# A change to a kernel

A Trainium2 kernel in Tile for eight cores. Each change is traced through the code before it is run; then its result is given, and at the end why.

## The inputs

From the reference program:

~~~python
kernel_name = 'mk_prb_d1_jaxref_r4_a6d52a'
~~~

The reference program's inputs, by name, type and shape, before any split over the cores:

~~~text
L0_attn_x: bfloat16 [1, 4096, 256]
L0_attn_Wq: bfloat16 [256, 256]
L0_attn_bq: bfloat16 [256]
L0_attn_Wk: bfloat16 [256, 256]
L0_attn_bk: bfloat16 [256]
L0_attn_Wv: bfloat16 [256, 256]
L0_attn_bv: bfloat16 [256]
L0_attn_Wo: bfloat16 [256, 256]
L0_attn_bo: bfloat16 [256]
L0_attn_gamma: bfloat16 [256]
L0_attn_beta: bfloat16 [256]
L0_attn_W1: bfloat16 [256, 1024]
L0_attn_b1: bfloat16 [1024]
L0_attn_W2: bfloat16 [1024, 256]
L0_attn_b2: bfloat16 [256]
L0_ffn_gate_w: bfloat16 [8, 256]
L0_ffn_gate_b: bfloat16 [8]
L0_ffn_up_w: bfloat16 [8, 816, 256]
L0_ffn_up_b: bfloat16 [8, 816]
L0_ffn_gp_w: bfloat16 [8, 816, 256]
L0_ffn_gp_b: bfloat16 [8, 816]
L0_ffn_down_w: bfloat16 [8, 256, 816]
L0_ffn_down_b: bfloat16 [8, 256]
~~~

## The kernel

This version passes the check below.

~~~python
import concourse.bass as bass
from concourse import mybir
from concourse.dve_ops import TENSOR_MUL_SAT, TENSOR_TENSOR_REDUCE_ADD_MIN
FP = mybir.dt.float32
BF = mybir.dt.bfloat16
I32 = mybir.dt.int32
I16 = mybir.dt.int16
U32 = mybir.dt.uint32
ACT = mybir.ActivationFunctionType
ALU = mybir.AluOpType
AX = mybir.AxisListType
ENG = mybir.EngineType
NEG = -1e30
BIG = 3.0e38
def input_shard_spec():
    return {}
def kernel(tc, ins, outs):
    nc = tc.nc
    x = ins["L0_attn_x"][0]
    out = outs[0][0]
    D, T, E, F, FF = 256, 512, 8, 816, 1024
    scale = 32.0 ** -0.5
    why = "the core index is in range(8)"
    with tc.sbuf_pool(name="const", bufs=1) as cp, \
         tc.sbuf_pool(name="work", bufs=2) as wp, \
         tc.psum_pool(name="psS", bufs=2) as psS, \
         tc.psum_pool(name="psA", bufs=2) as psA, \
         tc.psum_pool(name="psM", bufs=4) as psM:
        def ps(pool=psM):
            return pool.tile([128, 512], FP, name="mm", tag="mm")
        def psb(pool=psM):
            return pool.tile([128, 1024], BF, name="mmb", tag="mm")
        ident = cp.tile([128, 128], BF, name="ident")
        nc.gpsimd.memset(ident[:], 0.0)
        nc.gpsimd.affine_select(out=ident[:], in_=ident[:], compare_op=ALU.not_equal, fill=1.0,
                                base=0, pattern=[[-1, 128]], channel_multiplier=1)
        mhalf = cp.tile([128, 8], FP, name="mhalf")
        nc.gpsimd.memset(mhalf[:], -0.5)
        pid_s = nc.sync.partition_id()
        own = cp.tile([128, 4, D], BF, name="x_own")
        halo = cp.tile([128, D], BF, name="x_halo")
        lstart = nc.s_assert_within(pid_s * T - (pid_s > 0) * 64, 0, 4032, skip_runtime_bounds_check_because=why)
        rstart = nc.s_assert_within(pid_s * T + T - (pid_s > 6) * 64, 0, 4032, skip_runtime_bounds_check_because=why)
        nc.sync.dma_start(out=own[:], in_=x[bass.ds(pid_s * T, T), :].rearrange("(t p) d -> p t d", p=128))
        nc.sync.dma_start(out=halo[0:64, :], in_=x[bass.ds(lstart, 64), :])
        nc.sync.dma_start(out=halo[64:128, :], in_=x[bass.ds(rstart, 64), :])
        W = {}
        def load_w(n):
            W[n] = cp.tile([128, 2, D], BF, name=n)
            nc.sync.dma_start(out=W[n][:], in_=ins["L0_attn_" + n][:, :].rearrange("(k p) n -> p k n", p=128))
        for n in ("Wk", "Wq", "Wv"):
            load_w(n)
        w1 = cp.tile([128, 2, FF], BF, name="w1")
        w2 = cp.tile([128, 8, D], BF, name="w2")
        two = "(a b) -> a b"
        RQ, RK, RV, RGW, NA = 0, 2, 4, 6, 22
        rowa = cp.tile([NA, 128], BF, name="rowa")
        for at, n, src in ((RGW, 16, ins["L0_ffn_gate_w"][:, :].rearrange("e (k b) -> (e k) b", b=128)),
                           (RK, 2, ins["L0_attn_bk"][:].rearrange(two, b=128)),
                           (RQ, 2, ins["L0_attn_bq"][:].rearrange(two, b=128)),
                           (RV, 2, ins["L0_attn_bv"][:].rearrange(two, b=128))):
            nc.scalar.dma_start(out=rowa[at:at + n, :], in_=src)
        gbb = cp.tile([128, 1, E], BF, name="gbb")
        nc.scalar.dma_start(out=gbb[:, 0, :], in_=ins["L0_ffn_gate_b"][None, :].broadcast_to([128, E]))
        gT, uT, dT = [], [], []
        dL = cp.tile([128, E, D], BF, name="dL")
        for e in range(E):
            g = cp.tile([128, 2, F], BF, name=f"gT{e}")
            u = cp.tile([128, 2, F], BF, name=f"uT{e}")
            d = cp.tile([128, 6, D], BF, name=f"dT{e}")
            nc.sync.dma_start_transpose(out=g[:], in_=ins["L0_ffn_gp_w"][e])
            nc.sync.dma_start_transpose(out=u[:], in_=ins["L0_ffn_up_w"][e])
            if e == 0:
                load_w("Wo")
                nc.sync.dma_start_transpose(out=dL[:].rearrange("p e d -> p (e d)").rearrange("p (o n) -> p o n", o=1),
                                            in_=ins["L0_ffn_down_w"][:, :, 688:816].rearrange("e d f -> (e d) f"))
            nc.sync.dma_start_transpose(out=d[:], in_=ins["L0_ffn_down_w"][e][:, 0:768])
            gT.append(g); uT.append(u); dT.append(d)
            if e == 1:
                nc.sync.dma_start(out=w1[:], in_=ins["L0_attn_W1"][:, :].rearrange("(k p) n -> p k n", p=128))
                nc.sync.dma_start(out=w2[:], in_=ins["L0_attn_W2"][:, :].rearrange("(k p) n -> p k n", p=128))
        wq, wk, wv, wo = W["Wq"], W["Wk"], W["Wv"], W["Wo"]
        def down_w(e, m, k):
            return dT[e][:, m, k * 128:(k + 1) * 128] if m < 6 else dL[:, e, k * 128:(k + 1) * 128]
        ones = cp.tile([128, 128], BF, name="ones")
        nc.vector.memset(ones[:], 1.0)
        zero = cp.tile([128, 128], BF, name="zero")
        nc.vector.memset(zero[:], 0.0)
        tri = cp.tile([128, 128], BF, name="tri")
        nc.vector.memset(tri[:], 1.0)
        masks = cp.tile([128, 3, 256], BF, name="masks")
        nc.vector.memset(masks[:], 0.0)
        tab = cp.tile([128, 9, 64], BF, name="tab")
        nc.vector.memset(tab[:], 0.0)
        nc.vector.memset(tab[:, 0, :], NEG)
        nc.vector.memset(tab[:, 8, :], NEG)
        pid_v = nc.gpsimd.partition_id()
        for i in range(3):
            nc.gpsimd.affine_select(out=masks[:, i, :], in_=masks[:, i, :], compare_op=ALU.is_ge, fill=NEG,
                                    base=0, pattern=[[1, 256]], channel_multiplier=-1)
            nc.gpsimd.affine_select(out=masks[:, i, :], in_=masks[:, i, :], compare_op=ALU.is_ge, fill=NEG,
                                    base=128, pattern=[[-1, 256]], channel_multiplier=1)
            if i == 0:
                nc.gpsimd.tensor_tensor(out=masks[:, 0, 0:64], in0=masks[:, 0, 0:64],
                                        in1=tab[:, bass.ds(pid_v, 1), :], op=ALU.add)
        def ln_stats(src, n, nm):
            st = wp.tile([128, n, 6], FP, name="st" + nm)
            mv = wp.tile([128, n, 2], FP, name="mv" + nm)
            for i in range(n):
                nc.vector.bn_stats(out=st[:, i, :], in_=src(i))
            for i in range(n):
                nc.vector.bn_aggr(out=mv[:, i, :], in_=st[:, i, :])
            rs = wp.tile([128, n], FP, name="rs" + nm)
            nc.gpsimd.tensor_scalar(rs[:], mv[:, :, 1], 1e-5, None, ALU.add)
            nc.gpsimd.tensor_tensor(out=rs[:], in0=rs[:], in1=mhalf[:, 0:n], op=ALU.pow)
            return mv, rs
        with tc.high_priority():
            mv, rs = ln_stats(lambda i: own[:, i, :] if i < 4 else halo[:], 5, "1")
        xn = cp.tile([128, 5, D], BF, name="xn")
        for i in (4, 0, 1, 2, 3):
            src = own[:, i, :] if i < 4 else halo[:]
            nc.vector.tensor_scalar(xn[:, i, :], src, mv[:, i, 0:1], rs[:, i:i + 1], ALU.subtract, ALU.mult)
        nc.gpsimd.tensor_tensor(out=masks[:, 2, 192:256], in0=masks[:, 2, 192:256],
                                in1=tab[:, bass.ds(pid_v + 1, 1), :], op=ALU.add)
        nc.gpsimd.affine_select(out=tri[:], in_=tri[:], compare_op=ALU.is_ge, fill=0.0,
                                base=0, pattern=[[1, 128]], channel_multiplier=-1)
        iota8 = cp.tile([128, 1, E], FP, name="iota8")
        nc.gpsimd.iota(iota8[:], pattern=[[0, 1], [1, E]], base=0, channel_multiplier=0, allow_small_or_imprecise_dtypes=True)
        iotap = cp.tile([128, 1], FP, name="iotap")
        nc.gpsimd.iota(iotap[:], pattern=[[0, 1]], base=0, channel_multiplier=1, allow_small_or_imprecise_dtypes=True)
        iota = cp.tile([128, 1024], I16, name="iota")
        nc.gpsimd.iota(iota[:], pattern=[[1, 1024]], base=0, channel_multiplier=0)
        xT = cp.tile([128, 2, 512], BF, name="xT")
        for k in range(2):
            p = psb(psA)
            for t in range(4):
                nc.tensor.transpose(p[:, t * 128:(t + 1) * 128], own[:, t, k * 128:(k + 1) * 128], ident[:])
            nc.scalar.copy(xT[:, k, :], p[:, 0:512])
        cola = cp.tile([128, NA], FP, name="cola")
        colab = cp.tile([128, NA], BF, name="colab")
        p = psb(psA)
        nc.tensor.transpose(p[:, 0:NA], rowa[:], ident[0:NA, 0:NA])
        nc.vector.tensor_copy(cola[:], p[:, 0:NA])
        nc.vector.tensor_copy(colab[:], p[:, 0:NA])
        qb = cp.tile([128, 2], FP, name="qb")
        nc.vector.tensor_scalar(qb[:], cola[:, RQ:RQ + 2], scale, None, ALU.mult)
        gwT = colab[:, RGW:RGW + 16].rearrange("p (e k) -> p k e", k=2)
        pgate = ps(psA)
        for t in range(4):
            for k in range(2):
                nc.tensor.matmul(pgate[:, t * E:(t + 1) * E], xT[:, k, t * 128:(t + 1) * 128], gwT[:, k, :],
                                 start=k == 0, stop=k == 1)
        for k in range(2):
            nc.tensor.matmul(pgate[:, 32:40], ones[:], gwT[:, k, :], start=k == 0, stop=k == 1)
        xnT = cp.tile([128, 2, 640], BF, name="xnT")
        for k in range(2):
            p = psb()
            for t in range(4):
                nc.tensor.transpose(p[:, t * 128:(t + 1) * 128], xn[:, t, k * 128:(k + 1) * 128], ident[:])
            nc.tensor.transpose(p[:, 512:640], xn[:, 4, k * 128:(k + 1) * 128], ident[:])
            if k == 0:
                nc.vector.tensor_copy(xnT[:, k, 64:576], p[:, 0:512])
                nc.vector.tensor_copy(xnT[:, k, 0:64], p[:, 512:576])
                nc.vector.tensor_copy(xnT[:, k, 576:640], p[:, 576:640])
            else:
                nc.scalar.copy(xnT[:, k, 64:576], p[:, 0:512])
                nc.scalar.copy(xnT[:, k, 0:64], p[:, 512:576])
                nc.scalar.copy(xnT[:, k, 576:640], p[:, 576:640])
        qT = cp.tile([128, 2, 512], BF, name="qT")
        kT = cp.tile([128, 2, 640], BF, name="kT")
        for m in range(2):
            p = ps()
            for k in range(2):
                nc.tensor.matmul(p[:], wk[:, k, m * 128:(m + 1) * 128], xnT[:, k, 0:512], start=k == 0, stop=k == 1)
            nc.scalar.activation(kT[:, m, 0:512], p[:], ACT.Identity, bias=cola[:, RK + m:RK + m + 1])
            p = ps()
            for k in range(2):
                nc.tensor.matmul(p[:], wq[:, k, m * 128:(m + 1) * 128], xnT[:, k, 64:576], start=k == 0, stop=k == 1)
            nc.scalar.activation(qT[:, m, :], p[:], ACT.Identity, bias=qb[:, m:m + 1], scale=scale)
        v = cp.tile([128, 5, 8, 33], BF, name="v")
        nc.vector.memset(v[:, :, :, 32:33], 1.0)
        def late_keys():
            p = ps(psA)
            for m in range(2):
                for k in range(2):
                    nc.tensor.matmul(p[:, m * 128:(m + 1) * 128], wk[:, k, m * 128:(m + 1) * 128], xnT[:, k, 512:640],
                                     start=k == 0, stop=k == 1)
            for m in range(2):
                nc.scalar.activation(kT[:, m, 512:640], p[:, m * 128:(m + 1) * 128], ACT.Identity, bias=cola[:, RK + m:RK + m + 1])
        def values(j):
            p = ps(psA)
            for k in range(2):
                nc.tensor.matmul(p[:, 0:D], xnT[:, k, j * 128:(j + 1) * 128], wv[:, k, :], start=k == 0, stop=k == 1)
            nc.scalar.copy(v[:, j, :, 0:32], p[:, 0:D].rearrange("p (h d) -> p h d", h=8))
        lg = cp.tile([128, 4, E], FP, name="lg")
        G = cp.tile([128, 1, E], FP, name="G")
        nc.vector.tensor_copy(G[:, 0, :], pgate[:, 32:40])
        nc.vector.tensor_tensor(out=lg[:], in0=G[:].broadcast_to([128, 4, E]), in1=mv[:, 0:4, 0:1].broadcast_to([128, 4, E]), op=ALU.mult)
        nc.vector.tensor_tensor(out=lg[:], in0=pgate[:, 0:32].rearrange("p (t e) -> p t e", t=4), in1=lg[:], op=ALU.subtract)
        rs3 = rs[:].rearrange("p (t o) -> p t o", o=1)[:, 0:4, :]
        nc.vector.tensor_tensor(out=lg[:], in0=lg[:], in1=rs3.broadcast_to([128, 4, E]), op=ALU.mult)
        nc.vector.tensor_tensor(out=lg[:], in0=lg[:], in1=gbb[:].broadcast_to([128, 4, E]), op=ALU.add)
        top = cp.tile([128, 4, 8], FP, name="top")
        idx = cp.tile([128, 4, 8], U32, name="idx")
        for t in range(4):
            nc.vector.max(out=top[:, t, :], in_=lg[:, t, :])
        for t in range(4):
            nc.vector.max_index(idx[:, t, :], top[:, t, :], lg[:, t, :])
        idf = cp.tile([128, 4, 2], FP, name="idf")
        nc.vector.tensor_copy(idf[:], idx[:, :, 0:2])
        M = cp.tile([128, 2, 4, E], FP, name="M")
        L = cp.tile([128, 2, 4, E], FP, name="L")
        i8 = iota8[:].broadcast_to([128, 4, E])
        for r in range(2):
            ir = idf[:, :, r:r + 1].broadcast_to([128, 4, E])
            nc.vector.tensor_tensor(out=M[:, r], in0=i8, in1=ir, op=ALU.is_equal)
            nc.vector.tensor_tensor(out=L[:, r], in0=i8, in1=ir, op=ALU.is_gt)
        sel = cp.tile([128, 2, 4, E], BF, name="sel")
        nc.vector.tensor_tensor(out=sel[:, 0], in0=M[:, 0], in1=M[:, 1], op=ALU.add)
        nc.vector.tensor_tensor(out=sel[:, 1], in0=L[:, 0], in1=L[:, 1], op=ALU.add)
        p = ps(psA)
        pos_ps = p[:, 0:32].rearrange("p (t e) -> p t e", t=4)
        nc.tensor.matmul(p[:, 0:32], tri[:], sel[:, 0].rearrange("p t e -> p (t e)"), start=True, stop=False, skip_group_check=True)
        for s in range(1, 4):
            nc.tensor.matmul(p[:, s * E:32], ones[:], sel[:, 0, 0:4 - s].rearrange("p t e -> p (t e)"),
                             start=False, stop=s == 3, skip_group_check=True)
        p2 = ps(psA)
        for r in range(2):
            for t in range(4):
                nc.tensor.matmul(p2[:, r * E:(r + 1) * E], ones[:], sel[:, r, t, :], start=t == 0, stop=t == 3)
        cnt = cp.tile([128, 2, E], I32, name="cnt")
        nc.vector.tensor_scalar(cnt[:, 0, :], p2[:, 0:E], 1.0, None, ALU.max)
        nc.vector.tensor_copy(cnt[:, 1, :], p2[:, E:2 * E])
        pos = cp.tile([128, 4, E], FP, name="pos")
        posl = cp.tile([128, 4, E], FP, name="posl")
        nc.vector.tensor_copy(pos[:], pos_ps)
        nc.vector.tensor_tensor(out=posl[:], in0=pos[:], in1=sel[:, 0], op=ALU.mult)
        nc.vector.tensor_scalar(posl[:], posl[:], -1.0, None, ALU.add)
        offb = p2[:, E:2 * E].rearrange("p (o e) -> p o e", o=1).broadcast_to([128, 4, E])
        nc.vector.tensor_tensor(out=pos[:], in0=offb, in1=pos[:], op=ALU.add)
        RG, RB, R1, RD, RGP, NB = 0, 2, 4, 12, 28, 84
        rowb = cp.tile([NB, 128], BF, name="rowb")
        ubr = cp.tile([128, F], BF, name="ubr")
        nc.vector.memset(ubr[:], 0.0)
        gpb = ins["L0_ffn_gp_b"]
        nc.gpsimd.dma_start(out=ubr[0:E, :], in_=ins["L0_ffn_up_b"][:, :])
        for at, n, src in ((RGP, 48, gpb[:, 0:768].rearrange("e (m b) -> e m b", b=128)),
                           (RGP + 48, 8, gpb[:, 688:816]),
                           (RD, 16, ins["L0_ffn_down_b"][:, :].rearrange("e (k b) -> (e k) b", b=128)),
                           (R1, 8, ins["L0_attn_b1"][:].rearrange(two, b=128)),
                           (RG, 2, ins["L0_attn_gamma"][:].rearrange(two, b=128)),
                           (RB, 2, ins["L0_attn_beta"][:].rearrange(two, b=128))):
            nc.gpsimd.dma_start(out=rowb[at:at + n, :], in_=src)
        bc = cp.tile([128, 4, D], BF, name="bc")
        for i, n in ((3, "bo"), (1, "beta"), (2, "b2"), (0, "gamma")):
            nc.gpsimd.dma_start(out=bc[:, i, :], in_=ins["L0_attn_" + n][None, :].broadcast_to([128, D]))
        yT = []
        for e in range(2):
            yT.append(cp.tile([128, 2, 512], BF, name=f"yT{e}"))
            nc.vector.memset(yT[e][:], 0.0)
        yT = [yT[e % 2] for e in range(E)]
        colb = cp.tile([128, NB], FP, name="colb")
        p = psb(psA)
        nc.tensor.transpose(p[:, 0:NB], rowb[:], ident[0:NB, 0:NB])
        nc.vector.tensor_copy(colb[:], p[:, 0:NB])
        def col(r):
            return colb[:, r:r + 1]
        nc.vector.memset(dL[0:80, :, :], 0.0)
        hints = "an expert gets at most one slot per token"
        offs = {}
        def extents(e):
            offs[e] = nc.values_load(cnt[0:1, 1, e:e + 1], engines=[ENG.Pool], min_val=0, max_val=1024,
                                     skip_runtime_bounds_check_because=hints)
            for eng, et in ((nc.tensor, ENG.PE), (nc.scalar, ENG.Activation), (nc.vector, ENG.DVE)):
                n = nc.values_load(cnt[0:1, 0, e:e + 1], engines=[et], min_val=1, max_val=512,
                                   skip_runtime_bounds_check_because=hints)
                eng.move_shape([eng.shape_register(e)], [[(1, n)]])
                if et == ENG.PE:
                    eng.move_shape([eng.shape_register(8 + e)], [[(0, n)]])
                if et == ENG.Activation:
                    eng.move_shape([eng.shape_register(8 + e)], [[(1, n), (512, 7)]])
        def pe(ap, e):
            return ap.shape_from_register(nc.tensor.shape_register(e))
        def ac(ap, e):
            return ap.shape_from_register(nc.scalar.shape_register(e))
        def dv(ap, e):
            return ap.shape_from_register(nc.vector.shape_register(e))
        xres = cp.tile([128, 4, D], FP, name="xres")
        bow = cp.tile([128, 1, D], FP, name="bow")
        bowr = cp.tile([128, D], BF, name="bowr")
        nc.vector.memset(bowr[:], 0.0)
        pair = cp.tile([128, 128], BF, name="pair")
        nc.vector.memset(pair[:], 0.0)
        nc.vector.memset(pair[0:1, :], 1.0)
        nc.vector.memset(pair[32:33, :], 1.0)
        def residuals():
            p = ps(psA)
            for k in range(2):
                nc.tensor.matmul(p[:, 0:D], colab[:, RV + k:RV + k + 1].broadcast_to([128, 128]), wo[:, k, :], start=k == 0, stop=k == 1)
            nc.vector.tensor_tensor(out=bow[0:64, 0, :], in0=p[0:64, 0:D], in1=bc[0:64, 3, :], op=ALU.add)
            nc.vector.tensor_copy(bowr[0:1, :], bow[0:1, 0, :])
            nc.vector.tensor_copy(bowr[32:33, :], bow[32:33, 0, :])
            nc.vector.tensor_tensor(out=bowr[32:33, :], in0=bow[32:33, 0, :], in1=bowr[32:33, :], op=ALU.subtract)
            nc.gpsimd.tensor_tensor(out=bc[:, 2, :], in0=bc[:, 2, :], in1=bc[:, 1, :], op=ALU.add)
            for t in range(4):
                nc.gpsimd.tensor_tensor(out=xres[:, t, :], in0=own[:, t, :], in1=bc[:, 2, :], op=ALU.add)
        z = cp.tile([128, 4, D], BF, name="z")
        P, PT, oo, last = {}, {}, {}, {}
        def scores(t, g):
            mi = 0 if t == 0 else (2 if t == 3 else 1)
            if g == 0:
                P[t] = wp.tile([128, 8, 256], BF, name="P")
            mx = wp.tile([128, 2], FP, name="mx", bufs=4)
            S = psS.tile([128, 2, 256], FP, name="S")
            r = 32 * g
            for o in range(2):
                nc.tensor.matmul(S[:, o, :], qT[r:r + 32, o, t * 128:(t + 1) * 128],
                                 kT[r:r + 32, o, t * 128:t * 128 + 256], start=True, stop=True)
            for o in range(2):
                low = wp.tile([128, 256], FP, name="low", bufs=4)
                nc.vector.custom_op(TENSOR_TENSOR_REDUCE_ADD_MIN, out=low[:], in0=S[:, o, :], in1=masks[:, mi, :],
                                    s0=BIG, s1=-1.0, accum_out=mx[:, o:o + 1])
                last["exp"] = nc.scalar.activation(P[t][:, o * 4 + g, :], low[:], ACT.Exp, bias=mx[:, o:o + 1], scale=-1.0).ins
        def flip(t):
            PT[t] = wp.tile([128, 2, 8, 128], BF, name="PT")
            for kt in range(2):
                p = psb(psA)
                for h in range(8):
                    nc.tensor.transpose(p[:, h * 128:(h + 1) * 128], P[t][:, h, kt * 128:(kt + 1) * 128], ident[:])
                (nc.vector.tensor_copy if kt == 0 else nc.scalar.copy)(PT[t][:, kt, :, :], p[:].rearrange("p (h q) -> p h q", h=8))
        def pv(t):
            O = ps(psA)
            for h in range(8):
                for kt in range(2):
                    nc.tensor.matmul(O[:, h * 33:(h + 1) * 33], PT[t][:, kt, h, :], v[:, t + kt, h, :],
                                     start=kt == 0, stop=kt == 1)
            Ov = O[:, 0:264].rearrange("p (h d) -> p h d", h=8)
            rc = wp.tile([128, 8, 1], FP, name="rc")
            nc.vector.reciprocal(rc[:], Ov[:, :, 32:33])
            oo[t] = wp.tile([128, 8, 32], BF, name="o")
            nc.vector.tensor_tensor(out=oo[t][:], in0=Ov[:, :, 0:32], in1=rc[:].broadcast_to([128, 8, 32]), op=ALU.mult)
        oT = {}
        def turn(t):
            oT[t] = wp.tile([128, 2, 128], BF, name="oT")
            p = psb(psA)
            of = oo[t][:].rearrange("p h d -> p (h d)")
            for k in range(2):
                nc.tensor.transpose(p[:, k * 128:(k + 1) * 128], of[:, k * 128:(k + 1) * 128], ident[:])
            nc.vector.tensor_copy(oT[t][:], p[:, 0:256].rearrange("p (k q) -> p k q", k=2))
        def proj(t):
            p = ps(psA)
            nc.tensor.matmul(p[:, 0:D], ident[:], xn[:, t, :], start=True, stop=False)
            nc.tensor.matmul(p[:, 0:D], pair[:], bowr[:], start=False, stop=False)
            for k in range(2):
                nc.tensor.matmul(p[:, 0:D], oT[t][:, k, :], wo[:, k, :], start=False, stop=k == 1)
            held[t] = (p,) + ln_stats(lambda i: p[:, 0:D], 1, "2")
        held = {}
        def norm(t):
            p, mv2, rs2 = held.pop(t)
            nc.vector.tensor_scalar(z[:, t, :], p[:, 0:D], mv2[:, 0, 0:1], rs2[:, 0:1], ALU.subtract, ALU.mult)
            x1 = wp.tile([128, D], FP, name="x1", bufs=1)
            nc.gpsimd.tensor_tensor(out=x1[:], in0=z[:, t, :], in1=bc[:, 0, :], op=ALU.mult)
            nc.gpsimd.tensor_tensor(out=xres[:, t, :], in0=x1[:], in1=xres[:, t, :], op=ALU.add)
        x1T = cp.tile([128, 2, 512], BF, name="x1T", tag="xT")
        hT = cp.tile([128, 8, 512], BF, name="hT")
        def ffn_in(k):
            p = psb(psA)
            for t in range(4):
                nc.tensor.transpose(p[:, t * 128:(t + 1) * 128], z[:, t, k * 128:(k + 1) * 128], ident[:])
            nc.vector.tensor_scalar(x1T[:, k, :], p[:, 0:512], col(RG + k), col(RB + k), ALU.mult, ALU.add)
        def ffn_up(m):
            p = psS.tile([128, 512], FP, name="S")
            for k in range(2):
                nc.tensor.matmul(p[:], w1[:, k, m * 128:(m + 1) * 128], x1T[:, k, :], start=k == 0, stop=k == 1)
            with tc.issue_after(last["exp"]):
                last["gelu"] = nc.scalar.activation(hT[:, m, :], p[:], ACT.Gelu, bias=col(R1 + m)).ins
        def ffn_down(t):
            p = ps(psA)
            for k in range(8):
                nc.tensor.matmul(p[:, 0:D], hT[:, k, t * 128:(t + 1) * 128], w2[:, k, :], start=k == 0, stop=k == 7)
            nc.vector.tensor_tensor(out=xres[:, t, :], in0=p[:, 0:D], in1=xres[:, t, :], op=ALU.add)
        Yp = cp.tile([128, 2, 1536], BF, name="Yp")
        xg, hh = {}, {}
        Pe = {}
        def pick(e):
            extents(e)
            Pe[e] = wp.tile([128, 4, 512], BF, name="Pe")
            for t in range(4):
                nc.vector.tensor_scalar(dv(Pe[e][:, t, :], e), dv(iota[:, 0:512], e), posl[:, t, e:e + 1], None, ALU.is_equal)
        def gather(e):
            xg[e] = wp.tile([128, 2, 512], BF, name="xg")
            for k in range(2):
                p = ps()
                for t in range(4):
                    nc.tensor.matmul(pe(p[:], e), xn[:, t, k * 128:(k + 1) * 128], pe(Pe[e][:, t, :], e), start=t == 0, stop=t == 3)
                nc.scalar.activation(ac(xg[e][:, k, :], e), ac(p[:], e), ACT.Copy)
            hh[e] = wp.tile([128, 7, 512], BF, name="hh", bufs=3)
        gs = {}
        def gate(e, m):
            c0 = m * 128 if m < 6 else 688
            pg = ps()
            for k in range(2):
                nc.tensor.matmul(pe(pg[:], e), gT[e][:, k, c0:c0 + 128], pe(xg[e][:, k, :], e), start=k == 0, stop=k == 1)
            gs[e, m] = wp.tile([128, 512], BF, name="gs", bufs=3)
            nc.scalar.activation(ac(gs[e, m][:], e), ac(pg[:], e), ACT.Identity,
                                 bias=col(RGP + (e * 6 + m if m < 6 else 48 + e)))
        def glu(e, m):
            c0 = m * 128 if m < 6 else 688
            if m == 0:
                gate(e, 0)
            if m < 6:
                gate(e, m + 1)
            pu = ps()
            nc.tensor.matmul(pe(pu[:], e), ubr[:, c0:c0 + 128],
                             ident[:, e:e + 1].broadcast_to([128, 512]).shape_from_register(nc.tensor.shape_register(8 + e)),
                             start=True, stop=False)
            for k in range(2):
                nc.tensor.matmul(pe(pu[:], e), uT[e][:, k, c0:c0 + 128], pe(xg[e][:, k, :], e), start=False, stop=k == 1)
            nc.vector.custom_op(TENSOR_MUL_SAT, out=dv(hh[e][:, m, :], e), in0=dv(pu[:], e), in1=dv(gs[e, m][:], e), s0=BIG, s1=-BIG)
        def silu(e):
            with tc.issue_after(last["gelu"]):
                nc.scalar.activation(ac(hh[e][:], 8 + e), ac(hh[e][:], 8 + e), ACT.Silu)
        def down(e):
            for k in range(2):
                p = ps()
                for m in range(7):
                    nc.tensor.matmul(pe(p[:], e), down_w(e, m, k), pe(hh[e][:, m, :], e), start=m == 0, stop=m == 6)
                if k == 0:
                    nc.vector.tensor_scalar(dv(yT[e][:, k, :], e), dv(p[:], e), col(RD + 2 * e + k), None, ALU.add)
                else:
                    nc.scalar.activation(ac(yT[e][:, k, :], e), ac(p[:], e), ACT.Identity, bias=col(RD + 2 * e + k))
            nc.gpsimd.tensor_copy(Yp[:, :, bass.ds(offs[e], 512)], yT[e][:])
        meta = cp.tile([128, 2, 4, 3], BF, name="meta")
        gp = cp.tile([128, 2, 4], FP, name="gp")
        ms = cp.tile([128, 8, 4], FP, name="ms")
        C = []
        ex = cp.tile([128, 4, E], FP, name="ex")
        def soft():
            nc.vector.tensor_tensor(out=ex[:], in0=top[:], in1=top[:, :, 0:1].broadcast_to([128, 4, E]), op=ALU.subtract)
            nc.scalar.activation(ex[:], ex[:], ACT.Exp)
        def weights():
            Z = cp.tile([128, 4], FP, name="Z")
            nc.vector.tensor_reduce(out=Z[:], in_=ex[:], axis=AX.X, op=ALU.add)
            nc.vector.scalar_tensor_tensor(Z[:], Z[:], 1e-20, ex[:, :, 0], ALU.mult, ALU.add)
            nc.vector.tensor_tensor(out=Z[:], in0=Z[:], in1=ex[:, :, 1], op=ALU.add)
            nc.vector.reciprocal(Z[:], Z[:])
            for t in range(4):
                nc.vector.memset(meta[:, :, t, 0:1], 128.0 * t)
            for r in range(2):
                nc.vector.tensor_copy(meta[:, r, :, 1], iotap[:].broadcast_to([128, 4]))
                nc.vector.tensor_tensor(out=meta[:, r, :, 2], in0=ex[:, :, r], in1=Z[:], op=ALU.mult)
            for r in range(2):
                nc.vector.tensor_tensor(out=M[:, r], in0=M[:, r], in1=pos[:], op=ALU.mult)
                nc.vector.tensor_reduce(out=gp[:, r], in_=M[:, r], axis=AX.X, op=ALU.add)
            nc.vector.tensor_scalar(gp[:], gp[:], -1.0, None, ALU.add)
        pm = {}
        P2 = {}
        def mark(i):
            P2[i] = wp.tile([128, 1024], BF, name="P2", bufs=1)
            nc.vector.tensor_scalar(P2[i][:], iota[:], gp[:, i // 4, i % 4:i % 4 + 1], None, ALU.is_equal)
        def slots(i):
            if i == 0:
                pm[0] = ps(psA)
                nc.tensor.matmul(pm[0][:, 0:32], zero[:], ident[:, 0:32], start=True, stop=False, skip_group_check=True)
            for c in range(8):
                nc.tensor.matmul(pm[0][:, c * 4:c * 4 + 3], P2[i][:, c * 128:(c + 1) * 128], meta[:, i // 4, i % 4, :],
                                 start=False, stop=i == 7, skip_group_check=True)
            if i == 7:
                nc.vector.tensor_copy(ms[:, :, 0:3], pm[0][:, 0:32].rearrange("p (c f) -> p c f", c=8)[:, :, 0:3])
                nc.vector.tensor_tensor(out=ms[:, :, 3], in0=ms[:, :, 0], in1=ms[:, :, 1], op=ALU.add)
        def spread(c):
            if c % 4 == 0:
                C.append(wp.tile([128, 4, 512], BF, name="C", tag="P"))
            nc.vector.tensor_scalar(C[c // 4][:, c % 4, :], iota[:, 0:512], ms[:, c, 3:4], ms[:, c, 2:3], ALU.is_equal, ALU.mult)
        steps = {"S": scores, "T": flip, "V": pv, "O": turn, "W": proj, "Z": norm, "R": residuals, "X": soft, "Y": weights,
                 "q": values, "K": late_keys, "i": ffn_in, "f": ffn_up, "d": ffn_down, "p": pick, "G": gather, "m": glu,
                 "s": silu, "D": down, "k": mark, "l": slots, "c": spread}
        def run(a, b=""):
            a, b = a.split(), b.split()
            i = j = 0
            while i < len(a) or j < len(b):
                if j >= len(b) or (i < len(a) and i * len(b) <= j * len(a)):
                    w = a[i]
                    i += 1
                else:
                    w = b[j]
                    j += 1
                steps[w[0]](*[int(c) for c in w[1:]])
        with tc.manual_schedule(engines={ENG.PE, ENG.DVE}):
            run("S00 S01 q0 S02 q1 S03 p0 R X")
            run("S10 T0 S11 V0 q2 S12 O0 S13 W0 q3 S20 Z0",
                "G0 p1 m00 m01 m02 m03 G1 m04 m05 m06")
            run("T1 S21 V1 K S22 O1 S23 W1 q4 S30 Z1", "p2 m10 m11 m12 m13 m14 G2 m15 m16")
            run("T2 S31 V2 S32 O2 S33 W2 Y", "m20 m21 m22 m23")
            run("T3 Z2 V3 k0 O3 l0 W3 k1 Z3 l1", "p3 m24 m25 m26 G3")
            run("i0 i1 f0 f1 f2 f3 f4 f5 f6 f7", "k2 l2 k3 l3 k4 l4 k5 l5 k6 l6 k7 l7")
            run("s0 s1 D0 m30 s2 D1 m31 d0 p4 m32 D2 m33 d1 G4 m34 m35 m36")
            run("m40 s3 m41 m42 d2 D3 p5 m43 G5 m44 m45 d3 m46", "c0 c1 c2 c3")
            run("m50 s4 m51 m52 D4 p6 m53 G6 m54 m55 m56", "c4 c5 c6 c7")
            run("m60 s5 m61 m62 D5 p7 m63 G7 m64 m65 m66")
            run("m70 s6 m71 m72 D6 m73 m74 m75 m76 s7")
            run("D7")
        yn = [cp.tile([128, 4, D], BF, name="yna", tag="qT"), cp.tile([128, 4, D], BF, name="ynb", tag="z")]
        for h in range(2):
            p = psb()
            for c in range(4):
                for k in range(2):
                    nc.tensor.transpose(p[:, (c * 2 + k) * 128:(c * 2 + k + 1) * 128],
                                        Yp[:, k, (h * 4 + c) * 128:(h * 4 + c + 1) * 128], ident[:])
            pvw = p[:].rearrange("p (c d) -> p c d", c=4)
            if h == 0:
                nc.vector.tensor_copy(yn[0][:], pvw)
            else:
                nc.scalar.copy(yn[1][:], pvw)
        fin = cp.tile([128, 4, D], BF, name="fin", tag="kT")
        for t in range(4):
            p = ps()
            for c in range(8):
                nc.tensor.matmul(p[:, 0:D], C[c // 4][:, c % 4, t * 128:(t + 1) * 128], yn[c // 4][:, c % 4, :], start=c == 0, stop=c == 7)
            nc.vector.tensor_tensor(out=fin[:, t, :], in0=p[:, 0:D], in1=xres[:, t, :], op=ALU.add)
        every = [wp.tile([128, 8, D], BF, name=f"every{t}", tag="PT") for t in range(2)] + \
                [cp.tile([128, 8, D], BF, name=f"every{t}", tag=g) for t, g in ((2, "w1"), (3, "w2"))]
        ov = out[:, :].rearrange("(r t p) d -> t p r d", t=4, p=128)
        with tc.collective(replica_groups=[list(range(8))], shared_outs=[a[:] for a in every], sems=4) as cc:
            for t in range(4):
                cc.remote_dma_broadcast_einops(every[t][:], fin[:, t, :], remote_sem=cc.sems[t], repeat="R p f -> S p R f")
            for t in range(4):
                cc.wait_inc(cc.sems[t], 16, acquire=[every[t][:]])
                nc.sync.dma_start(out=ov[t], in_=every[t][:])
~~~

## The check

Each version is built for the chip and then run in the instruction-level simulator with its race detector on. The run must end, and the outputs must be finite and agree with the reference within bounds. A version can fail by a data race, a semaphore race, a deadlock, NaN or inf, wrong values, a read of memory that it has not written, or a refusal by the build. The simulator fills memory that was never written with NaN and refuses most reads of bytes that still belong to an earlier tile. Tile gives a tile its slot at its first write; tiles of one tag take their slots in the order in which the code first writes them, while other ready work may be reordered; a deadlock over slots is found when the kernel is built.

## Change 1, to the kernel above

~~~diff
--- before.py
+++ after.py
@@ -265,7 +265,8 @@
         nc.vector.tensor_copy(colb[:], p[:, 0:NB])
         def col(r):
             return colb[:, r:r + 1]
-        nc.vector.memset(dL[0:80, :, :], 0.0)
+        def trim():
+            nc.vector.memset(dL[0:80, :, :], 0.0)
         hints = "an expert gets at most one slot per token"
         offs = {}
         def extents(e):
@@ -372,7 +373,7 @@
             p = psS.tile([128, 512], FP, name="S")
             for k in range(2):
                 nc.tensor.matmul(p[:], w1[:, k, m * 128:(m + 1) * 128], x1T[:, k, :], start=k == 0, stop=k == 1)
-            with tc.issue_after(last["exp"]):
+            with tc.issue_after(last["silu"]):
                 last["gelu"] = nc.scalar.activation(hT[:, m, :], p[:], ACT.Gelu, bias=col(R1 + m)).ins
         def ffn_down(t):
             p = ps(psA)
@@ -418,8 +419,8 @@
                 nc.tensor.matmul(pe(pu[:], e), uT[e][:, k, c0:c0 + 128], pe(xg[e][:, k, :], e), start=False, stop=k == 1)
             nc.vector.custom_op(TENSOR_MUL_SAT, out=dv(hh[e][:, m, :], e), in0=dv(pu[:], e), in1=dv(gs[e, m][:], e), s0=BIG, s1=-BIG)
         def silu(e):
-            with tc.issue_after(last["gelu"]):
-                nc.scalar.activation(ac(hh[e][:], 8 + e), ac(hh[e][:], 8 + e), ACT.Silu)
+            with tc.issue_after(last["gelu"] if "gelu" in last else last["exp"]):
+                last["silu"] = nc.scalar.activation(ac(hh[e][:], 8 + e), ac(hh[e][:], 8 + e), ACT.Silu).ins
         def down(e):
             for k in range(2):
                 p = ps()
@@ -474,7 +475,7 @@
             nc.vector.tensor_scalar(C[c // 4][:, c % 4, :], iota[:, 0:512], ms[:, c, 3:4], ms[:, c, 2:3], ALU.is_equal, ALU.mult)
         steps = {"S": scores, "T": flip, "V": pv, "O": turn, "W": proj, "Z": norm, "R": residuals, "X": soft, "Y": weights,
                  "q": values, "K": late_keys, "i": ffn_in, "f": ffn_up, "d": ffn_down, "p": pick, "G": gather, "m": glu,
-                 "s": silu, "D": down, "k": mark, "l": slots, "c": spread}
+                 "s": silu, "D": down, "k": mark, "l": slots, "c": spread, "N": trim}
         def run(a, b=""):
             a, b = a.split(), b.split()
             i = j = 0
@@ -490,15 +491,14 @@
             run("S00 S01 q0 S02 q1 S03 p0 R X")
             run("S10 T0 S11 V0 q2 S12 O0 S13 W0 q3 S20 Z0",
                 "G0 p1 m00 m01 m02 m03 G1 m04 m05 m06")
-            run("T1 S21 V1 K S22 O1 S23 W1 q4 S30 Z1", "p2 m10 m11 m12 m13 m14 G2 m15 m16")
-            run("T2 S31 V2 S32 O2 S33 W2 Y", "m20 m21 m22 m23")
-            run("T3 Z2 V3 k0 O3 l0 W3 k1 Z3 l1", "p3 m24 m25 m26 G3")
-            run("i0 i1 f0 f1 f2 f3 f4 f5 f6 f7", "k2 l2 k3 l3 k4 l4 k5 l5 k6 l6 k7 l7")
-            run("s0 s1 D0 m30 s2 D1 m31 d0 p4 m32 D2 m33 d1 G4 m34 m35 m36")
-            run("m40 s3 m41 m42 d2 D3 p5 m43 G5 m44 m45 d3 m46", "c0 c1 c2 c3")
-            run("m50 s4 m51 m52 D4 p6 m53 G6 m54 m55 m56", "c4 c5 c6 c7")
-            run("m60 s5 m61 m62 D5 p7 m63 G7 m64 m65 m66")
-            run("m70 s6 m71 m72 D6 m73 m74 m75 m76 s7")
+            run("T1 S21 V1 K S22 O1 S23 W1 q4 S30 Z1", "N p2 m10 m11 m12 m13 m14 G2 m15 m16")
+            run("T2 S31 V2 S32 O2 S33 W2", "m20 m21 m22 m23")
+            run("s0 s1 T3 Z2 p3 V3 D0 O3 D1 Y W3 Z3", "m24 m25 m26 s2 G3 m30 m31")
+            run("i0 D2 k0 i1 f0 f1 f2 l0 k1 f3 f4 f5 l1 k2 f6 f7", "m32 m33 p4 m34 G4 m35 m36 m40 m41")
+            run("s3 m42 l2 k3 d0 D3 m43 l3 k4 p5 d1 m44 l4 k5 G5 m45 d2 m46 l5 k6")
+            run("m50 s4 m51 d3 l6 k7 m52 D4 p6 m53 l7 G6 m54 m55 m56", "c0 c1")
+            run("m60 s5 m61 m62 D5 p7 m63 G7 m64 m65 m66", "c2 c3 c4")
+            run("m70 s6 m71 m72 D6 m73 m74 m75 m76 s7", "c5 c6 c7")
             run("D7")
         yn = [cp.tile([128, 4, D], BF, name="yna", tag="qT"), cp.tile([128, 4, D], BF, name="ynb", tag="z")]
         for h in range(2):
~~~

### Trace

1. The diff, hunk by hunk.
- `trim()` wraps the DVE memset of `dL[0:80]`.
- `ffn_up` places its Gelu behind `last["silu"]` instead of `last["exp"]`.
- `silu` issues behind `last["gelu"]` if present, else `last["exp"]`, and records `last["silu"]`.
- `steps` gains `"N": trim`.
- The run lists change: N in line 3, silus and downs earlier, `Y` moved after line 4, `k`/`l` spread over lines 6 to 8, `c` over lines 8 to 10. Tags touched by timing: hh (3), gs (3), xg (2), Pe (2), P2 (1), P/C (2), psA (2), psM (4), psS (2). No shape changes.

2. `trim`. Is `dL` zeroed before it is read? In line 3, a has 11 items and b has 10, so the order starts T1, N. The transposing DMA that writes `dL` is traced far earlier, so the memset is ordered after it by the tile's write history. The first reader is `down_w(0, 6, k)` in D0, line 5. N precedes it in trace order, so PE waits for the memset. Rows 0 to 79 hold columns 688 to 767, which `dT` already covers. The suspicion closes.

3. The `last` keys. Does `last["exp"]` exist at s0? Scores S00 to S33 all lie in lines 1 to 4, and s0 opens line 5, so it is S33's second Exp. Does `last["silu"]` exist at f0? s0, s1 and s2 are all in line 5; f0 is in line 6. s3 in line 7 takes f7's Gelu. Can the edges form a cycle? Gelu f0 follows Silu s2, which needs m26's DVE product, which stands before f0 in trace order. Silu s3 follows Gelu f7, also earlier. Every edge points backward in trace order, so there is no cycle.

4. Line 5 merged: `i * 7 <= j * 12` gives s0 m24 s1 m25 T3 Z2 m26 p3 V3 s2 D0 G3 O3 D1 m30 Y W3 m31 Z3. hh has three slots: m30 first writes hh[3], needing hh[0], whose last readers are D0's matmuls, earlier on PE. m40 needs hh[1], read by D1 in line 5. m50 needs hh[2], read by D2 in line 6. m60 needs hh[3], read by D3 in line 7. m70 needs hh[4], read by D4 in line 8. Each release precedes its claim.

5. psA with two slots. W2 holds one bank until Z2. T3 falls between them and uses the other bank twice, the second time after the DVE copy of the first, which stands before Z2. W3 holds one until Z3, with only psM work between. Then `pm[0]` holds one from l0 to l7. Its neighbours there are d0, d1, d2, d3, each releasing its bank with one DVE add before the next. i0 and i1 precede l0. The `pm[0]` bank is opened by one `start=True` matmul over 32 columns; the others live in other banks, so no first matmul clears its bits. This closes.

6. P2 with one slot. Is each `k(i+1)` after `l(i)`? Line 6 order in a: k0, l0, k1, l1, k2. Line 7: l2 k3 l3 k4 l4 k5 l5 k6. Line 8: l6 k7 l7. Each reuse follows the reader. `gp` and `meta` come from Y in line 5, before k0 and l0. This closes.

7. `spread` reads `ms[:, c, 3:4]` and `ms[:, c, 2:3]`. The only writers of `ms` are in `slots`, under `if i == 7`:
`nc.vector.tensor_copy(ms[:, :, 0:3], ...)` and `nc.vector.tensor_tensor(out=ms[:, :, 3], ...)`. So every `c` step must be traced after l7. l7 is the eleventh item of line 8's a, and c0 c1 is the b of that same line. Does the interleave put them after it?

8. The merge by hand for line 8: len(a) = 15 (m50 s4 m51 d3 l6 k7 m52 D4 p6 m53 l7 G6 m54 m55 m56), len(b) = 2. The test is `i * len(b) <= j * len(a)`.
- i=0, j=0: 0 <= 0, so m50 runs; i=1.
- i=1, j=0: 2 <= 0 is false, so c0 runs; j=1.
- i=1 to 7, j=1: 2i is at most 14, which is <= 15, so s4 m51 d3 l6 k7 m52 D4 run; i=8.
- i=8, j=1: 16 <= 15 is false, so c1 runs; j=2.
- b is exhausted: p6 m53 l7 G6 m54 m55 m56.
The order is m50 c0 s4 m51 d3 l6 k7 m52 D4 c1 p6 m53 l7 and the rest. Both c0 and c1 stand before l7.

9. What does c0 read? `ms = cp.tile([128, 8, 4], FP, name="ms")` has no memset anywhere. At c0 no instruction writing `ms` has been traced, so no read-after-write edge exists. DVE is in `manual_schedule`, so c0 stays ahead of l7's copies in program order. Hence c0 reads `ms[:, 0, 3:4]` and `ms[:, 0, 2:3]` as scalar operands with nothing written, and the tile has not even been given its slot by a first write. c1 repeats this with chunk 1.

10. Did the earlier list have the same property? There, l7 ended line 6's b and c0 sat in line 8, so the order held; the new list removes it. Lines 9 and 10 (c2 to c7) come after l7 and are fine.

11. The C slots: c0 claims a "P" slot after T2 has read P[2]; c4 in line 10 claims another after T3. The tag holds. The Trainium skill's Vector page accepts the [P, 1] scalars, so the operands are legal; only their contents are missing.

12. Weighing: slots, issue edges, the P2 chain and the moved memset all close. The merge in line 8 is deterministic Python and places c0 and c1 before the only writes of `ms` on every schedule. The forecast is a read of never-written memory by c0's `tensor_scalar`, met before any NaN could travel through C[0] to the output.

Verdict before the run: it reads memory that it has not written, or goes out of bounds (chance of passing: 3 in 100).

### Result

The version read memory that it had not written, or went out of bounds.

~~~text
concourse.bass_interp.WorkerFailure: Worker process crashed during simulation: 1 (exit code 1), 2 (exit code 1), 3 (exit code 1), 4 (exit code 1), 5 (exit code 1), 6 (exit code 1), 7 (exit code 1), 8 (exit code 1)
Worker 1 raised RuntimeError: Attempt to read data for sbuf tensor ms_413 (id: 90) accessed memory that's uninitialized
(The other workers' errors are in this exception's `raised`, and on stderr.)
~~~

## Trying a fix

Steps 8 and 9 found this fault: the uninitialized sbuf tensor `ms_413` (id 90), reported by worker 1, is the `ms` tile there. The repair must trace `c0` and `c1` after `l7`; fixing the merged line keeps the other new orders.

~~~diff
--- before.py
+++ after.py
@@ -497,5 +497,5 @@
             run("i0 D2 k0 i1 f0 f1 f2 l0 k1 f3 f4 f5 l1 k2 f6 f7", "m32 m33 p4 m34 G4 m35 m36 m40 m41")
             run("s3 m42 l2 k3 d0 D3 m43 l3 k4 p5 d1 m44 l4 k5 G5 m45 d2 m46 l5 k6")
-            run("m50 s4 m51 d3 l6 k7 m52 D4 p6 m53 l7 G6 m54 m55 m56", "c0 c1")
+            run("m50 s4 m51 d3 l6 k7 m52 D4 p6 m53 l7 G6 m54 c0 m55 c1 m56")
             run("m60 s5 m61 m62 D5 p7 m63 G7 m64 m65 m66", "c2 c3 c4")
             run("m70 s6 m71 m72 D6 m73 m74 m75 m76 s7", "c5 c6 c7")
~~~

With no second list in that line, `c0` and `c1` follow `l7` literally, so both writes of `ms` precede every `spread`, and `c2` to `c7` remain later and in order. `C[0]` now claims its slot later, long after `T2` and `T3`, so the "P" tag gains no conflict. What remains is a second fault in the moved silu, down and slot steps hidden by the first; recounting their merges shows each producer before its reader. Chance of passing: 90 in 100.

The patched version passed the check.

The pass confirms that the uninitialized read was the only failure this check met. It does not test each moved step alone, and the patched version was not run on a chip. The patch cures the fault: `c0` and `c1` now read written values. It gives up only their early places; the order of the other steps stands. Opening the second list of the next `run` line with them would also serve.

## Why change 1 failed

A tile read must be traced after the write that supplies it: Tile can order a read only behind a write already traced. The code and the message carry this rule. Before the change, `l7` closed a `run` line that stood before the one with `c0`, which protected `spread`. By the code a chip would be harmed too: chunks 0 and 1 of `C[0]` would be built from leftover SBUF bytes (not run).

The trace in hindsight. Steps 7 to 9 decided it: the sole writer of `ms`, then the merge worked by hand, which recounts correctly. One statement in step 11 is false: "c4 in line 10 claims another after T3". `c4` stands in line 9, in `"c2 c3 c4"`. The slot conclusion survives, since `T3` is in line 5. The patched version keeps the moved `trim`, the Silu and Gelu edges and the P2 chain, so its pass bears those closings out together in the simulator, though not one by one. No second fault showed.

To carry over. When steps are regrouped into two lists that a proportional merge interleaves, run the merge by hand and check that each step reading a tile lands after the step, here a conditional last one, that alone writes it.
